# A change to a kernel

A Trainium2 kernel in raw Bass. Each change is traced through the code before it is run; then its result is given, and at the end why.

## The inputs

From the reference program:

~~~python
kernel_name = 'mk_gnn_resnorm_d2_gnn_r8_8ad2d4'
~~~

The reference program's inputs, by name, type and shape:

~~~text
x: float32 [6250, 256]
src: int32 [200000]
dst: int32 [200000]
edge_weight: float32 [200000]
L0_gnn_W: float32 [256, 256]
L1_gnn_Wp: float32 [256, 20]
L1_gnn_bp: float32 [20]
L1_gnn_gp: float32 [20]
L1_gnn_betap: float32 [20]
L1_gnn_Wk: float32 [400, 256]
L1_gnn_bk: float32 [256]
L1_gnn_gk: float32 [256]
L1_gnn_betak: float32 [256]
L1_gnn_We: float32 [512, 1]
L1_gnn_be: float32 [1]
L1_gnn_Wn: float32 [256, 256]
L1_gnn_bn: float32 [256]
L1_gnn_W_ih: float32 [768, 256]
L1_gnn_W_hh: float32 [768, 256]
L1_gnn_b_ih: float32 [768]
L1_gnn_b_hh: float32 [768]
L1_gnn_g_ln: float32 [256]
L1_gnn_beta_ln: float32 [256]
L1_gnn_Wc: float32 [512, 256]
L1_gnn_bc: float32 [256]
L1_gnn_gc: float32 [256]
L1_gnn_betac: float32 [256]
~~~

## The kernel

This version passes the check below. Parts that the changes do not touch are left out, as marked.

~~~python
from contextlib import ExitStack
import concourse.bass as bass
from concourse import mybir
P = 128
D = 256
K = 20
G = 4
GE = G * P
EPS = 1e-5
FAR = 1 << 24
MSG = D + 1
KA = K + 1
# ... lines 13 to 15 left out
BN = 6
KM = BN * KA
RES = P // BN
QN = RES * BN
SG = 16
ST = SG // G
UN = 4
# ... lines 23 to 47 left out
def at(a, i, n=1, step=1):
    if isinstance(i, int):
        return a[:, i * step:i * step + n]
    return a[:, bass.ds(i * step, n)]
# ... lines 52 to 55 left out
def gnn_program(nc, io, V, E, EP):
# ... lines 57 to 68 left out
    NBK = -(-V // BN)
# ... lines 70 to 72 left out
    NS = -(-((E + P * NBK) // P) // (SG * UN)) * UN
    TE = NS * SG
# ... lines 75 to 80 left out
    assert BP == TSR * TSC and RB * RES <= BP and NBK <= RB * RES and TE - SG >= (E + P * NBK) // P
    NA = NT * MSG
    MASKW = -(-NB * ET // 4)
    SPARE = max(MASKW, NA + G * MSG)
    assert E == EP * ET and ET == SL * SC and GP <= P and EP <= P and NB <= P
    with ExitStack() as ctx:
# ... lines 87 to 96 left out
        hist_dram = nc.dram_tensor("hist_dram", [(NS - 1) * QN, 2 * MSG], F32).ap()
        rec_dram = nc.dram_tensor("rec_dram", [E + GE, 4], F32).ap()
        slot_dram = nc.dram_tensor("slot_dram", [EP, ET], F32).ap()
        msg_dram = nc.dram_tensor("msg_dram", [E + GE, MSG], F32).ap()
# ... lines 101 to 106 left out
        ps = ctx.enter_context(nc.psum_tensor("ps", [P, 8, 512], F32))
# ... lines 108 to 126 left out
        before = arena_n[:, SPARE:SPARE + P]
        cmp = arena_n[:, SPARE + P:SPARE + P + NCM * NB].rearrange("p (a b) -> p a b", a=NCM)
        weighed = arena_n[:, SPARE + P + NCM * NB:SPARE + P + 2 * NCM * NB].rearrange("p (a b) -> p a b", a=NCM)
        tail = agg_all[:, 0:G * MSG]
# ... lines 131 to 142 left out
        tile_bk, first_sg, last_t = c(2, NS)[0:SG], c(2, RB), c(2, TSC)[0:TSR]
# ... lines 144 to 163 left out
        acc = c(2, 2 * MSG)
        sums_sb = mark[:, 0:D]
        assert 3 * TE + 4 * MSG <= 6 * ET
# ... lines 167 to 186 left out
        msgs = c(4, G, MSG)
# ... lines 188 to 191 left out
        assert KA * HC <= 4 * G * MSG + 4 * NX
        c = cutter(arena_n)
        feat, m_ring = c(UN, SG, ROW), c(SG, HC)
        prods, prods_t = c(2, G * KM), c(2, 4 * P)
        lgm, e1, cm, cb, cx, ex_c = [c(P) for _ in range(6)]
        hrow = arena_n[:, 0:2 * NA]
        c = cutter(arena_e)
        hgb = c(2, SG, MSG + 1)
        ps_k, ps_c = c(MSG), c(MSG)
# ... lines 201 to 231 left out
        idxs = sb("idxs", [P, UN, SG], I32)
# ... lines 233 to 237 left out
        slot_of, keep = sb("slot_of", [P, NS]), sb("keep", [P, NS])
# ... lines 239 to 245 left out
        iota_sg = sb("iota_sg", [P, NS])
        betak_b, nbetak_b = (sb(n, [P, D]) for n in ("betak_b", "nbetak_b"))
# ... lines 248 to 251 left out
        lgx = sb("lgx", [P, 2, SG])
        mrow, mold = sb("mrow", [P, 2]), sb("mold", [P, 2])
        mgs, mks, dif, fac, fack = (sb(n, [P, 1]) for n in ("mgs", "mks", "dif", "fac", "fack"))
        var, std, rstd = sb("var", [P, 2, SG]), sb("std", [P, 2, SG]), sb("rstd", [P, 2, SG])
# ... lines 256 to 278 left out
        n_lin, n_var, n_std, n_x1, n_xst = (sem("n_" + n) for n in (
            "linear", "variance", "deviation", "x1", "x1_stored"))
# ... lines 281 to 292 left out
        e_feat = [[sem(f"e_rows{u}{q}") for q in range(ST)] for u in range(2)]
        e_mld = [sem(f"e_m_loaded{q}") for q in range(ST)]
        e_idx, e_oh, e_a, e_t, e_at, e_h, e_sq, e_sd, e_rs, e_hg, e_clip = (sem("e_" + n) for n in (
            "indices", "onehots", "products", "turned", "turned_sbuf", "linear", "squares", "deviation", "rstd",
            "copied", "clipped"))
        e_hga = sem("e_copied_by_scalar")
        e_x, e_t1, e_mr, e_e1, e_t2, e_ohx = (sem("e_" + n) for n in (
            "logits", "logits_t", "row_max", "exponentials", "exponentials_t", "weighted_onehots"))
        e_pk, e_pc, e_ps = (sem("e_" + n) for n in (
            "kron_summed", "context_summed", "rows_of_tiles"))
        e_cm, e_t3, e_dif, e_exc, e_t4, e_cx, e_k2, e_acc = (sem("e_" + n) for n in (
            "slot_logits", "slot_logits_t", "differences", "slot_exponentials", "slot_exponentials_t",
            "slot_weights", "slots_summed", "slots_added"))
        e_hist = [sem(f"e_sums_stored{q}") for q in range(2)]
# ... lines 307 to 313 left out
        f_var, f_std, f_cat, f_ct, f_cts, f_lin, f_out, f_st = (sem("f_" + n) for n in (
            "variance", "deviation", "features", "features_t", "features_t_sbuf", "linear", "result", "stored"))
# ... lines 316 to 318 left out
        def last_loop(engine, body, before=None, after=None):
# ... lines 320 to 334 left out
        def tiles_of(engine, tiles, g, n):
            _, v = nc.values_load_multi_w_load_instructions(
                tiles[0:1, bass.ds(g, n)], engines=[engine], min_val=0, max_val=NT - 1,
                skip_runtime_bounds_check_because="the map is clamped to the last tile")
# ... lines 339 to 351 left out
        def past(engine, sem, n):
            if not isinstance(n, int) or n > 0:
                engine.wait_ge(sem, n)
        def own(a):
            return a[:, 0:4 * (GE // 4 + BN)].rearrange("p (s x) -> p s x", s=ST)[:, :, 0:GE // 4].rearrange(
                "p s (j y) -> p s j y", j=G)[:, :, :, 0:BN]
        def own_rows(a):
            return a.rearrange("p (j y) -> p j y", j=G)[:, :, 0:ST * BN].rearrange("p j (s n) -> p s j n", s=ST)
        def turned_tiles(m):
            return (TE - 1 - m) // MP + 1
        def bank_of(i):
            return 2 if i == SG - 1 else 1 + i % 3
        def last_in_bank(i):
            return {0: 4, 1: 2, 2: 4, SG - 1: 2}.get(i, 3)
        def quad(it, k):
            if isinstance(it, int) and it * UN * ST + k < 0:
                return None
            return it * UN + k // ST, (k // ST) % UN, k % ST
        def earlier(it, main, n):
            g, u, _ = main
            return None if isinstance(it, int) and g < n else (g - n, (u - n) % UN)
        block = ctx.enter_context(nc.Block())
        @block.sync
        def _(sp):
# ... lines 376 to 387 left out
            def load_edge_tiles():
                sp.wait_ge(s_mapst, 48 + 80)
                with nc.allow_non_contiguous_dma("maps turned"):
                    sp.dma_start(tile_bk[:, 0, :], tilef_dram[1, 0:TE].rearrange("(g i) -> i g", i=SG)).then_inc(s_tmapld, 16)
                    for n in range(BN):
                        sp.dma_start(first_sg[n:QN:BN, 0, :],
# ... lines 394 to 427 left out
            xv = x_all.rearrange("p (t c) -> p t c", c=MSG)
# ... lines 429 to 439 left out
            sp.sem_inc(s_recs, HEAD)
            with sp.Fori(0, NGM) as it:
                start = first_rows(block_row, it * G, G)
                sp.wait_ge(s_recs, 64 * it + HEAD)
                for j in range(G):
                    sp.dma_start(at(rec_all, it * G + j, 4, 4),
# ... lines 446 to 460 left out
            def store_m(t, node):
                sp.wait_ge(n_ma, 5 * t + 3)
                sp.sem_inc(e_gate, 1)
                sp.wait_ge(n_md, 5 * t + 2)
                sp.sem_inc(e_gate, 1)
# ... lines 466 to 469 left out
                sp.sem_inc(e_gate, 1)
                sp.wait_ge(n_md, 5 * t + 5)
                sp.sem_inc(e_gate, 1)
                sp.wait_ge(n_nb, t + 1)
                sp.sem_inc(e_gate, 1)
                sp.dma_start(rows(m_dram, t)[:, low:KA * HC], arena_e[:, low:KA * HC]).then_inc(n_m1, 16)
                if node is not None:
                    store_row(node)
            def store_x1(t):
                sp.wait_ge(n_x1, t + 1)
                sp.sem_inc(e_gate, 1)
                sp.dma_start(rows(x1_dram, t), x1_sb[:, :]).then_inc(n_xst, 16)
            def store_row(t):
                sp.wait_ge(n_row, t + 1)
                sp.sem_inc(e_gate, 1)
                sp.dma_start(rows(tab_dram, t), row).then_inc(n_st, 16)
            store_x1(0)
            store_x1(1)
            store_row(0)
            with sp.Fori(1, NT - 1) as t:
                store_m(t - 1, t)
            store_m(NT - 2, None)
            store_row(NT - 1)
            store_m(NT - 1, None)
            sp.wait_ge(n_m0, 16 * NT)
# ... lines 495 to 501 stand in the diff
                for u in range(UN):
                    _, row_m = nc.values_load_multi_w_load_instructions(
                        m_row[0:1, bass.ds(it * (UN * SG) + u * SG, SG)], engines=[ENG.SP], min_val=0, max_val=KM * (NBK - 1),
                        skip_runtime_bounds_check_because="the buckets are clamped to their number")
                    for s in range(ST):
                        past(sp, e_h, it * (UN * SG) + (u * SG + (s + 1) * G - SG))
                        sp.sem_inc(e_gate, 1)
                        for i in range(s * G, (s + 1) * G):
                            sp.dma_start(m_ring[0:KM, i, :], m_rows[bass.ds(row_m[i], KM), :]).then_inc(e_mld[s], 16)
                    if not is_zero(it) or u == 3:
                        store_sums(it * UN + (u - 3), u - 3)
            load_m(0)
            with sp.Fori(1, NS // UN) as it:
# ... lines 515 to 522 stand in the diff
            sp.dma_start(raw_w[:, 6:12, :], io["L1_gnn_W_hh"].rearrange("(a p) d -> p a d", p=P)).then_inc(f_w, 16)
            sp.dma_start(wc, io["L1_gnn_Wc"].rearrange("(a p) d -> p a d", p=P)).then_inc(f_w, 16)
            for dst, name in ((gln_b, "g_ln"), (bln_b, "beta_ln"), (gc_b, "gc"), (bc_b, "betac")):
                sp.dma_start(dst, io["L1_gnn_" + name].partition_broadcast(P)).then_inc(f_w, 16)
            sp.dma_start(gk_col[:, 0, :], io["L1_gnn_gk"].rearrange("(c p) -> p c", p=P),
                         allow_slow_non_contiguous=True).then_inc(f_w, 16)
            b_ih, b_hh = (io["L1_gnn_" + n].unsqueeze(0) for n in ("b_ih", "b_hh"))
            sp.dma_start(bias_r[0:1, 0:3 * D], b_ih).then_inc(f_w, 16)
            sp.dma_start(brz_r[0:1, :], b_hh[:, 0:2 * D]).then_inc(f_w, 16)
            sp.dma_start(bias_r[0:1, 3 * D:4 * D], b_hh[:, 2 * D:3 * D]).then_inc(f_w, 16)
            sp.dma_start(bcr_r[0:1, :], io["L1_gnn_bc"].unsqueeze(0)).then_inc(f_w, 16)
            def load_x1(t, q):
                sp.dma_start(xf[q], rows(x1_dram, t)).then_inc(f_x, 16)
            def store(t, n=P):
                sp.wait_ge(f_out, nth(t))
                sp.dma_start(rows(io["out"], t, n), outb[0:n, :]).then_inc(f_st, 16)
            load_x1(0, 0)
            sp.wait_ge(f_x, 16)
            load_x1(1, 1)
# ... lines 542 to 552 left out
        def _(pool):
# ... lines 554 to 574 left out
            step(nc.gpsimd.iota(iota_sg[:, :], [[1, NS]], base=0, channel_multiplier=0,
# ... lines 576 to 585 left out
            step(nc.gpsimd.iota(own_rows(sel[:, :]), [[G, ST], [1, G], [0, BN]], base=0, channel_multiplier=0,
                                allow_small_or_imprecise_dtypes=True))
            step(nc.gpsimd.memset(n_of[:, :], 999.0))
            step(nc.gpsimd.iota(own_rows(n_of[:, :]), [[0, ST], [0, G], [1, BN]], base=0, channel_multiplier=0,
# ... lines 590 to 592 left out
            pool.sem_inc(m_gate, HEAD)
# ... lines 594 to 635 left out
            with pool.If(nc.values_load(moved_i[0:1, 0:1], engines=[ENG.Pool], min_val=0, max_val=E,
                                        skip_runtime_bounds_check_because="a count of edges") > 0):
                count_and_place()
                with pool.Fori(0, SL) as it:
                    nc.gpsimd.tensor_tensor(stage[0:EP, 0:4 * SC], at(recs, it, 4 * SC, 4 * SC), ones[0:EP, 0:4 * SC],
                                            ALU.mult).then_inc(s_stage, 1)
                    nc.gpsimd.tensor_tensor(stage[0:EP, 4 * SC:6 * SC], at(erecs, it, 2 * SC, 2 * SC), ones[0:EP, 0:2 * SC],
                                            ALU.mult).then_inc(s_stage, 1)
                    nc.gpsimd.tensor_tensor(sidx_f, at(slot_f, it, SC, SC), ones[0:EP, 0:SC],
# ... lines 645 to 660 left out
            pool.sem_inc(s_order, 1)
# ... lines 662 to 670 left out
            with pool.Fori(0, NGM // 4) as it:
                for u in range(4):
                    pool.wait_ge(m_loc, nth(it * 4 + u))
                    pool.wait_ge(m_msg, nth((it * 4 + u) * 4 + 3, HEAD))
                    pool.sem_inc(m_gate, 1)
# ... lines 676 to 683 left out
            pool.wait_ge(n_nb, NT)
            def gather_rows(it):
                for u in range(UN):
                    g = it * UN + u
                    pool.wait_ge(e_idx, g + 1)
                    for i in range(SG):
                        if i % G == 0:
                            past(pool, e_pc, (g - UN) * SG + i + G)
                            past(pool, e_a, (g - 2) * ST + i // G + 1)
                            pool.sem_inc(e_gate, 1)
                        nc.gpsimd.indirect_dma_start(
                            out=feat[:, u, i, :], out_offset=None, in_=tab_dram,
                            in_offset=bass.IndirectOffsetOnAxis(ap=idxs[:, u, i:i + 1].bitcast(U32), axis=0),
                        ).then_inc(e_feat[u % 2][i // G], 16)
            gather_rows(0)
            with pool.Fori(1, NS // UN) as it:
                gather_rows(it)
            for u in range(2):
                for q in range(ST):
# ... lines 703 to 711 stand in the diff
                nc.gpsimd.indirect_dma_start(
                    out=hrow[:, 2 * MSG * t:2 * MSG * (t + 1)], out_offset=None, in_=hist_dram,
                    in_offset=bass.IndirectOffsetOnAxis(ap=sums_i[:, t:t + 1].bitcast(U32), axis=0),
                ).then_inc(f_h[t % 2], 16)
        @block.scalar
        def _(act):
            step = Chain(act, act_steps)
            act.wait_ge(s_wzero, 1)
            L1 = "L1_gnn_"
            act.dma_start(bk_b[:, :], io[L1 + "bk"].partition_broadcast(P)).then_inc(s_wt, 16)
            act.dma_start(wt_b[:, 0:D], io[L1 + "bn"].partition_broadcast(P)).then_inc(s_wt, 16)
            act.dma_start(wt_b[:, D:D + 1], io[L1 + "be"].partition_broadcast(P)).then_inc(s_wt, 16)
            act.dma_start(wt_b[:, PS0:PS0 + K], io[L1 + "bp"].partition_broadcast(P)).then_inc(s_wt, 16)
            act.dma_start(gk_b[:, :], io[L1 + "gk"].partition_broadcast(P)).then_inc(s_wt, 16)
            for dst, name in ((betak_b, "betak"), (gp_b, "gp"), (betap_b, "betap")):
                act.dma_start(dst[:, :], io[L1 + name].partition_broadcast(P)).then_inc(s_wt, 16)
            def count_sides(k, b):
                past(act, s_side, b + k * NB)
                nc.scalar.activation(apart, (dst_bk, src_bk)[k], ACT.Sign, bias=at(bk_edge[0:EP, :], b),
                                     accum_out=at(sides[0:EP, k, :], b)).then_inc(s_side, 1)
            def mask_bucket(b, q):
                past(act, s_prod, b - 1)
                act.wait_ge(s_side, b + 2 * NB)
                step(nc.scalar.activation(apart, src_bk, ACT.Abs, bias=at(bk_no[0:EP, :], b)))
# ... lines 736 to 766 left out
            act.sem_inc(m_msg, HEAD)
# ... lines 768 to 790 left out
            def sums_rows(t):
                past(act, n_at, t)
                nc.scalar.activation(sums_sb, at(agg_all, t, D, MSG), ACT.Copy).then_inc(n_sums, 1)
# ... lines 794 to 833 left out
            def evacuate(q):
                g, u, s = q
                n = g * ST + s
# ... lines 837 to 839 left out
            def square(q, j):
                g, u, s = q
                i = s * G + j
                t = g * SG + i
# ... lines 844 to 848 left out
                                     accum_out=var[:, u % 2, i:i + 1]).then_inc(e_sq, 1)
            def copied(q):
                g, u, s = q
                i = s * G + GD
                past(act, e_pk, (g - 2) * SG + (i + 1))
                nc.scalar.activation(hgb[:, u % 2, i, 0:HC], ps[:, bank_of(i), 0:HC], ACT.Copy).then_inc(e_hga, 1)
            def deviations(g, b):
                act.wait_ge(e_sq, (g + 1) * SG)
                past(act, e_rs, g - 1)
                nc.scalar.activation(std[:, b, :], var[:, b, :], ACT.Sqrt, bias=eps_c[:, :]).then_inc(e_sd, 1)
            def exponentials(g, b):
                act.wait_ge(e_mr, g + 1)
                past(act, e_t2, g)
                nc.scalar.activation(e1, ps[:, 6, 0:P], ACT.Exp, scale=-1.0, bias=mrow[:, b:b + 1]).then_inc(e_e1, 1)
            def slot_exponentials(g, b):
                act.wait_ge(e_dif, g + 1)
                nc.scalar.activation(fac[0:QN, :], dif[0:QN, :], ACT.Exp)
                past(act, e_t4, g)
                nc.scalar.activation(ex_c[0:QN, :], ps[0:QN, 6, 0:P], ACT.Exp, scale=-1.0,
# ... lines 868 to 878 stand in the diff
                    main, turned = quad(it, k - 2), quad(it, k - 1)
                    if main is None:
                        if turned is not None:
                            evacuate(turned)
                            square(turned, 0)
                        continue
                    g, u, s = main
                    one, two = earlier(it, main, 1), earlier(it, main, 2)
                    evacuate(turned)
                    square(main, 1)
                    if s == 0 and one is not None:
                        deviations(one[0], one[1] % 2)
                    if s == 1 and two is not None:
                        kron_rows(two[0])
                    if s == 2 and two is not None:
                        context_rows(two[0])
                    square(main, 2)
                    if s == 1 and two is not None:
                        slot_exponentials(two[0], two[1] % 2)
                    if s == 2 and one is not None:
                        exponentials(one[0], one[1] % 2)
                    square(main, 3)
                    square(turned, 0)
                    copied(main)
            edge_functions(0)
            with act.Fori(1, NS // UN) as it:
                edge_functions(it)
            context_rows(NS - 3)
            exponentials(NS - 2, (NS - 2) % 2)
            kron_rows(NS - 2)
            slot_exponentials(NS - 2, (NS - 2) % 2)
            context_rows(NS - 2)
# ... lines 911 to 942 left out
        def _(dve):
# ... lines 944 to 946 left out
            tt, ts, stt = nc.vector.tensor_tensor, nc.vector.tensor_scalar, nc.vector.scalar_tensor_tensor
# ... lines 948 to 954 left out
            def count_buckets():
# ... lines 956 to 972 left out
                def digits_of(b, q):
                    past(dve, s_hist, b - 1)
                    tt(oh_lo[0:EP, q], at(lo_f, b, SC, SC).unsqueeze(2).broadcast_to([EP, SC, LO]),
                       iota[0:EP, 0:LO].unsqueeze(1).broadcast_to([EP, SC, LO]), ALU.is_equal)
                    tt(oh_hi[0:EP, q], at(hi_f, b, SC, SC).unsqueeze(2).broadcast_to([EP, SC, HI]),
# ... lines 978 to 989 left out
            def map_buckets():
# ... lines 991 to 1010 left out
                for m in range(MP):
                    step(ts(tjunk[0], tend, at(tix, m), 0.0, ALU.is_le, ALU.add, accum_out=at(tbk, m)))
                    step(stt(out=tjunk[1], in0=tend, scalar=at(tix, m), in1=short_b, op0=ALU.is_le, op1=ALU.mult,
                             accum_out=at(tblock, m)))
# ... lines 1015 to 1022 left out
            def turns(x, k):
                step(ts(x[:, 1], x[:, 0], float(QN - BN) / 2, 1.0 / QN, ALU.subtract, ALU.mult))
                step(ts(x[:, 1], x[:, 1], ROUND, ROUND, ALU.add, ALU.subtract))
                return stt(out=x[:, 0], in0=x[:, 1], scalar=-float(QN), in1=x[:, 0], op0=ALU.mult, op1=ALU.add)
            def map_slots():
                dve.wait_ge(s_tmapld, 16 * (BN + 2))
                turns(tile_bk, 0).then_inc(s_spread, 1)
                step(nc.vector.tensor_copy(first_i[0:QN, :], first_sg[0:QN, 0, :]))
                step(ts(first_i[0:QN, :], first_i[0:QN, :], 4, None, ALU.arith_shift_right))
                step(nc.vector.tensor_copy(first_sg[0:QN, 1, :], first_i[0:QN, :]))
                step(nc.vector.memset(keep[:, :], 0.0))
                for m in range(RB):
                    step(stt(out=keep[0:QN, :], in0=iota_sg[0:QN, :], scalar=first_sg[0:QN, 1, m:m + 1], in1=keep[0:QN, :],
                             op0=ALU.is_equal, op1=ALU.add))
                step(ts(keep[0:QN, :], keep[0:QN, :], -1.0, 1.0, ALU.mult, ALU.add))
# ... lines 1038 to 1042 left out
                step(stt(out=last_t[:, 1, :], in0=last_t[:, 1, :], scalar=float(QN), in1=turn6[:, 0], op0=ALU.mult, op1=ALU.add))
# ... lines 1044 to 1047 left out
                step(ts(slot_of[:, :], ps[:, 6, 0:NS], gap[:, :], None, ALU.add))
# ... lines 1049 to 1055 left out
            dve.sem_inc(s_const, 1)
            count_buckets()
            map_buckets()
            for k in range(2):
# ... lines 1060 to 1070 left out
                step(stt(out=base[0:EP, :], in0=base[0:EP, :], scalar=-1.0, in1=ps[0:EP, 5, 0:NB],
# ... lines 1072 to 1085 left out
                step(stt(out=short, in0=gsz, scalar=-float(size), in1=total[:, 0:NB],
# ... lines 1087 to 1089 left out
                step(stt(out=sum_k, in0=group_no[0:n, :], scalar=float(size), in1=sum_k,
# ... lines 1091 to 1100 left out
            with dve.Fori(0, NB // 2) as it:
                step.loop(held, it, 2)
                for q in range(2):
                    m = mask[q]
                    dve.wait_ge(s_side, nth(it * 2 + q, 2 * NB))
                    step(nc.vector.tensor_tensor_scan(scan[q], one_row, m, at(base[0:EP, :], it * 2 + q),
# ... lines 1107 to 1113 left out
            nc.vector.memset(x_all[:, (NT - 1) * MSG:NT * MSG], 0.0).then_inc(s_tail, 1)
# ... lines 1115 to 1144 left out
            def prepare_messages(it):
                step.loop(held, it, 28)
                for u in range(4):
# ... lines 1148 to 1153 left out
                    step(move(recq[:, u, :], at(rec_all, g, 16, 16)))
                    local, there = rec(u)[:, :, 1], rec(u)[:, :, 3]
                    step(stt(out=local, in0=at(block_left, g, G, G), scalar=slot_end[:, :], in1=local,
# ... lines 1157 to 1188 left out
            step(ts(nbetak_b[:, :], betak_b[:, :], -1.0, None, ALU.mult))
# ... lines 1190 to 1197 left out
            def mask_pads(g, u):
                local = msgs[:, u, :, D]
                step(stt(out=local, in0=slot128[:, :], scalar=at(left, g), in1=local,
# ... lines 1201 to 1204 left out
            dve.sem_inc(a_add, HEAD)
            with dve.Fori(0, NG // 4) as it:
                step.loop(held, it, 4)
                nt = tiles_of(ENG.DVE, tile_of, it * 4, 4)
                for u in range(4):
# ... lines 1210 to 1216 left out
                    tt(at(agg_all, nt[u], D, MSG), at(agg_all, nt[u], D, MSG), ps[:, q, 0:D], ALU.add).then_inc(a_add, 1)
# ... lines 1218 to 1241 left out
            def residual(t):
                dve.wait_ge(n_lin, t + 1)
                step(stt(out=y_sb[:, :], in0=ps[:, 2, 0:D], scalar=0.0, in1=at(x_all, t, D, MSG),
# ... lines 1245 to 1297 left out
            node_stage(0, None, None)
            node_stage(1, 0, None)
            held = step.done - PERN
            with dve.Fori(1, NT - 1) as t:
                step.loop(held, t, PERN)
                node_stage(t + 1, t, t - 1)
            step.loop_ended(held, NT - 1, PERN)
            node_stage(None, NT - 1, NT - 2)
            node_stage(None, None, NT - 1)
            dve.wait_ge(n_row, NT)
            dve.wait_ge(n_st, 16 * NT)
            dve.wait_ge(n_xst, 16 * NT)
            step(nc.vector.memset(oh[:, :, :], 0.0))
            step(nc.vector.memset(ohx[:, :, :], 0.0))
            step(nc.vector.memset(lgm, 0.0))
            dve.wait_ge(n_m0, 16 * NT)
            dve.wait_ge(n_m1, 16 * NT)
            step(nc.vector.memset(hgb[:, :, :, HC:HC + 1], 1.0))
            step(nc.vector.memset(mold[:, :], 0.0))
# ... lines 1317 to 1322 stand in the diff
            def onehots(g, u):
                past(dve, e_pk, (g - 3) * SG)
                tt(own(oh[:, u, :]),
                   local_of[:, bass.ds(g * SG, SG)].rearrange("p (s j) -> p s j", s=ST).unsqueeze(3).broadcast_to([P, ST, G, BN]),
                   iota[:, 0:BN].unsqueeze(1).unsqueeze(1).broadcast_to([P, ST, G, BN]), ALU.is_equal).then_inc(e_oh, 1)
            def products(q, it):
                g, u, s = q
                n = g * ST + s
                dve.wait_ge(e_oh, g + 1)
                dve.wait_ge(e_feat[u % 2][s], it * (32 * G) + 16 * G * (u // 2 + 1))
                past(dve, e_t, n - 1)
                tt(prods[:, s % 2, :].rearrange("p (j n a) -> p j n a", j=G, n=BN),
                   feat[:, u, s * G:(s + 1) * G, PS0:PS0 + KA].unsqueeze(2).broadcast_to([P, G, BN, KA]),
                   oh[:, u, s * P:(s + 1) * P].rearrange("p (j y) -> p j y", j=G)[:, :, s * BN:(s + 1) * BN]
                   .unsqueeze(3).broadcast_to([P, G, BN, KA]), ALU.mult).then_inc(e_a, 1)
            def copied(q, j):
                g, u, s = q
                i = s * G + j
                dve.wait_ge(e_sq, g * SG + (i + 1))
                if j == 0:
                    past(dve, e_pk, (g - 2) * SG + (i + G))
                nc.vector.tensor_copy(hgb[:, u % 2, i, 0:HC], ps[:, bank_of(i), 0:HC]).then_inc(e_hg, 1)
            def all_copied(g):
                dve.wait_ge(e_hg, (g + 1) * (ST * GD))
                dve.wait_ge(e_hga, (g + 1) * ST)
            def logits(g, u):
# ... lines 1349 to 1351 left out
                past(dve, e_t1, g)
                tt(own_rows(lgm), lgx[:, 1, :].rearrange("p (s j) -> p s j", s=ST).unsqueeze(3).broadcast_to([P, ST, G, BN]),
                   own(oh[:, u, :]), ALU.mult).then_inc(e_x, 1)
            def row_max(g, u):
                dve.wait_ge(e_t1, g + 1)
                nc.vector.tensor_reduce(mrow[:, u % 2:u % 2 + 1], ps[:, 6, 0:P], AX_X, ALU.min).then_inc(e_mr, 1)
            def weighted_onehots(g, u):
                dve.wait_ge(e_t2, g + 1)
                past(dve, e_pc, (g - 1) * SG)
                tt(own(ohx[:, u % 2, :]), own_rows(ps[:, 7, 0:P]), own(oh[:, u, :]), ALU.mult).then_inc(e_ohx, 1)
                dve.wait_ge(e_mr, g + 1)
                past(dve, e_t3, g)
                ts(cm[:, 0:QN], iota[:, 0:QN], at(slot_of, g), mrow[:, u % 2:u % 2 + 1],
                   ALU.is_equal, ALU.mult).then_inc(e_cm, 1)
            def slot_max(g, u):
                dve.wait_ge(e_t3, g + 1)
                new, old = mold[0:QN, u % 2:u % 2 + 1], mold[0:QN, 1 - u % 2:2 - u % 2]
                step(nc.vector.tensor_reduce(mgs[0:QN, :], ps[0:QN, 6, 0:P], AX_X, ALU.min))
                step(tt(mks[0:QN, :], old, at(keep[0:QN, :], g), ALU.mult))
# ... lines 1371 to 1391 stand in the diff
                    all_copied(g)
# ... lines 1393 to 1399 stand in the diff
                past(dve, e_clip, (g - 1) * SG)
                nc.vector.reciprocal(rstd[:, u % 2, :], std[:, u % 2, :]).then_inc(e_rs, 1)
            def edge_stages(it):
                for k in range(UN * ST):
                    here, main = quad(it, k), quad(it, k - 2)
                    if here[2] == 0:
                        take_indices(here[0] + 3, (here[1] + 3) % UN)
                        onehots(here[0], here[1])
                    if main is None:
                        products(here, it)
                        continue
                    g, u, s = main
                    one, two, three = (earlier(it, main, n) for n in (1, 2, 3))
# ... lines 1413 to 1419 stand in the diff
                        row_max(*one)
                    products(here, it)
# ... lines 1422 to 1427 stand in the diff
                        if s == 0:
                            reciprocals(*one)
# ... lines 1430 to 1441 stand in the diff
            step.loop_ended(held - PERE, NS // UN, PERE)
            last = NS - 2
            row_max(last, last % UN)
# ... lines 1445 to 1457 stand in the diff
            for c in range(2):
                step(ts(wc[:, 2 + c, :], wc[:, 2 + c, :], gk_col[:, 1, c:c + 1], None, ALU.mult))
            tt(bias_r[0:1, 0:2 * D], bias_r[0:1, 0:2 * D], brz_r[0:1, :], ALU.add).then_inc(f_bias, 1)
            def last_norm(out, src, var, std, i):
                norm_stats(src, var)
                return normalize(out, src, std, nth(i))
            def sums_at(t, lo):
                return hrow[:, 2 * MSG * t + lo:2 * MSG * t + lo + MSG] if isinstance(t, int) else \
                    hrow[:, bass.ds(t * (2 * MSG) + lo, MSG)]
            def context_of(t, q):
                att = sums_at(t, MSG)
                dve.wait_ge(f_h[q], t * 8 + (16 - 8 * q))
                step(ts(st[:, 10:11], att[:, D:MSG], 1e-30, None, ALU.max))
                step(nc.vector.reciprocal(st[:, 11:12], st[:, 10:11]))
                if not is_zero(t):
                    dve.wait_ge(f_t, nth(t - 1))
                ts(ctx_f, att[:, 0:D], st[:, 11:12], 0.0, ALU.mult, ALU.max).then_inc(f_pre, 1)
            def features(t, q):
                ksum, gates_n = sums_at(t, 0), ps[:, 2 + 4 * q, :]
# ... lines 1477 to 1483 left out
                step(stt(out=cat[:, D:2 * D], in0=betak_b[:, :], scalar=ksum[:, D:MSG], in1=ksum[:, 0:D],
# ... lines 1485 to 1493 left out
            def result(t, q):
# ... lines 1495 to 1498 left out
                step(stt(out=yb, in0=ya, scalar=0.0, in1=xr[q], op0=ALU.max, op1=ALU.add))
# ... lines 1500 to 1527 left out
        def _(pe):
            mm = nc.tensor.matmul
# ... lines 1530 to 1533 left out
            pe.sem_inc(s_psum, HEAD)
            def total_buckets(k):
                pe.wait_ge(s_counted, k + 1)
                pe.wait_ge(s_map, k)
                mm(ps[:, 4, 0:NB], ones[0:EP, :], cnt[0:EP, :], start=True, stop=True)
                mm(ps[0:EP, 5, 0:NB], before[0:EP, 0:EP], cnt[0:EP, :], start=True, stop=True).then_inc(s_totals, 1)
            def count_digits(b, q, first=False, last=False):
                pe.wait_ge(s_lo, b + 1)
                for c in range(4):
                    ins = mm(ps[:, 6, 0:4 * HI], oh_lo[0:EP, q, 4 * c:4 * c + 4, :].rearrange("p c l -> p (c l)"),
                             oh_hi[0:EP, q, 4 * c:4 * c + 4, :].rearrange("p c l -> p (c l)"),
                             start=(first and c == 0), stop=(last and c == 3))
# ... lines 1546 to 1552 left out
            count_digits(SL - 1, 1, last=True)
            pe.wait_ge(s_spread, 1)
            flat = spread.rearrange("p h l -> p (h l)")
            for i in range(-(-BP // 512)):
                n = min(512, BP - 512 * i)
                ins = mm(ps[:, i, 0:n], ones[:, :], flat[:, 512 * i:512 * i + n], start=True, stop=True)
# ... lines 1559 to 1561 left out
            mm(ps[:, 6, 0:NS], sel[0:SG, :], tile_bk[:, 0, :], start=True, stop=True)
            mm(ps[:, 7, 0:1], n_of[0:1, :], ones[0:1, 0:1], start=True, stop=True).then_inc(s_bsums, 1)
            total_buckets(1)
            pe.wait_ge(s_bsums, 1)
            def add_product(b, q, first=False, last=False):
                pe.wait_ge(s_prod, nth(b))
                for i in range(-(-ET // 512)):
                    n = min(512, ET - 512 * i)
                    ins = mm(ps[0:EP, i, 0:n], ident[0:EP, 0:EP], prod[q][:, i * 512:i * 512 + n],
                             start=first, stop=last)
# ... lines 1572 to 1578 left out
            add_product(NB - 1, 1, last=True)
            pe.wait_ge(s_moved, 1)
            mm(ps[:, 4, 0:1], ones[0:EP, :], moved[0:EP, :], start=True, stop=True).then_inc(s_moved, 1)
# ... lines 1582 to 1599 left out
            pe.sem_inc(m_oht, HEAD)
            with pe.Fori(0, NGM // 4) as it:
                nt = tiles_of(ENG.PE, block_tile, it * (4 * G), 4 * G)
                for u in range(4):
# ... lines 1604 to 1609 left out
                    for j in range(G):
                        pe.wait_ge(m_msg, nth((g - 1) * 4 + j, HEAD))
                        mm(ps[:, 2 + j, 0:D], oh_t[:, q, j * P:(j + 1) * P], at(x_all, nt[u * G + j], D, MSG),
                           start=True, stop=True).then_inc(m_x, 1)
            pe.sem_inc(a_sum, HEAD)
            with pe.Fori(0, NG // 4) as it:
                for u in range(4):
# ... lines 1617 to 1619 left out
                    for j in range(G):
                        ins = mm(ps[:, q, 0:D], oh[:, q, j * P:(j + 1) * P], msgs[:, u, j, 0:D],
# ... lines 1622 to 1626 left out
            def m_part(t, u):
# ... lines 1628 to 1632 left out
                mm(ps[:, 4 + u % 4, :], pj_t[lo:lo + K, :], wk[lo:lo + K, u // 4, :, :].rearrange("p h d -> p (h d)"),
# ... lines 1634 to 1651 left out
            def sums_linear(t):
                pe.wait_ge(n_ats, t + 1)
                past(pe, n_var, t)
                for c in range(2):
                    ins = mm(ps[:, 2, 0:D], tr2[:, 0, c * P:(c + 1) * P], w0_t[:, c * D:(c + 1) * D],
                             start=(c == 0), stop=(c == 1))
                ins.then_inc(n_lin, 1)
            def table_products(t):
                pe.wait_ge(n_xts, t + 1)
                past(pe, n_hv, t)
                for c in range(2):
                    ins = mm(ps[:, 3, 0:ROW], tr2[:, 1, c * P:(c + 1) * P], wt[:, c, :],
# ... lines 1664 to 1689 left out
            def turn_products(q):
                g, u, s = q
                n = g * ST + s
# ... lines 1693 to 1697 left out
            def linear(q, j):
                g, u, s = q
                i = s * G + j
                t = g * SG + i
                if j == 0:
                    pe.wait_ge(e_at, g * ST + s + 1)
                    pe.wait_ge(e_mld[s], 16 * G * (g + 1))
                quads, r = divmod(i - last_in_bank(i), G)
                if r < GD:
                    past(pe, e_hg, g * (ST * GD) + (quads * GD + r + 1))
                else:
                    past(pe, e_hga, g * ST + (quads + 1))
                mm(ps[:, bank_of(i), 0:HC], prods_t[0:KM, s % 2, j * P:(j + 1) * P], m_ring[0:KM, i, :],
                   start=True, stop=True).then_inc(e_h, 1)
            def sum_kron(g, u, s):
                if s == 0:
                    past(pe, e_ps, 2 * g - 1)
                for j in range(G):
                    i = s * G + j
                    pe.wait_ge(e_clip, g * SG + (i + 1))
                    mm(ps[32 * j:32 * (j + 1), 4, 0:MSG], oh[:, u, 32 * i:32 * (i + 1)], hgb[:, u % 2, i, 1:1 + MSG],
                       start=(s == 0), stop=(s == ST - 1)).then_inc(e_pk, 1)
            def sum_context(g, u, s):
                if s == 0:
                    pe.wait_ge(e_ohx, g + 1)
                    past(pe, e_ps, 2 * g)
                for j in range(G):
                    i = s * G + j
                    mm(ps[32 * j:32 * (j + 1), 5, 0:MSG], ohx[:, u % 2, 32 * i:32 * (i + 1)], feat[:, u, i, 0:MSG],
                       start=(s == 0), stop=(s == ST - 1)).then_inc(e_pc, 1)
            def turn_logits(g):
                pe.wait_ge(e_x, g + 1)
                past(pe, e_exc, g)
                turn(ps[:, 6, 0:P], lgm).then_inc(e_t1, 1)
# ... lines 1732 to 1754 stand in the diff
                if s == 0 and two is not None:
                    turn_slot_logits(two[0])
                    sum_kron(*two, ST - 1)
                    sum_context(*two, 2)
                    sum_context(*two, 3)
                if s > 0 and one is not None:
                    sum_kron(*one, s - 1)
                if s == 1 and one is not None:
                    turn_logits(one[0])
                if s == 3:
                    if one is not None:
# ... lines 1766 to 1772 stand in the diff
                    if main is not None:
                        linear(main, 1)
                    if turned is not None:
# ... lines 1776 to 1787 stand in the diff
                        softmax_products(it, main)
            pe.wait_ge(n_ma, 5 * NT)
            pe.wait_ge(n_md, 5 * NT)
            edge_products(0)
# ... lines 1792 to 1812 stand in the diff
                    ins = turn(ps[:, b, r * P:(r + 1) * P], raw_w[:, 6 * (b // 3) + o, c * P:(c + 1) * P])
                ins.then_inc(f_wp, 1)
            pe.wait_ge(f_ws, 6)
            pe.wait_ge(f_bias, 1)
            def turn_inputs(t, q):
                pe.wait_ge(f_pre, nth(t))
                pe.wait_ge(f_x, 16 * (t + 1))
                past(pe, f_ts, t)
                for c in range(2):
                    turn(ps[:, 0, c * P:(c + 1) * P], ctx_f[:, c * P:(c + 1) * P])
                for c in range(2):
                    ins = turn(ps[:, 0, (2 + c) * P:(3 + c) * P], xf[q][:, c * P:(c + 1) * P])
                ins.then_inc(f_t, 1)
            def gate_products(t, q):
                rz_ps, n_ps = ps[:, 1 + 4 * q, :], ps[:, 2 + 4 * q, :]
                pe.wait_ge(f_ts, nth(t))
                mm(rz_ps, ones[0:1, :], bias_r[0:1, 0:2 * D], start=True, stop=False)
                for x, w in ((0, wih_t), (2, whh_t)):
                    for c in range(2):
                        mm(rz_ps, tr4[:, (x + c) * P:(x + c + 1) * P], w[:, c * 3 * D:c * 3 * D + 2 * D],
                           start=False, stop=(x == 2 and c == 1))
                mm(n_ps, ones[0:1, :], bias_r[0:1, 2 * D:4 * D], start=True, stop=False)
                for x, w in ((0, wih_t), (2, whh_t)):
                    for c in range(2):
                        ins = mm(n_ps[:, x * P:x * P + D], tr4[:, (x + c) * P:(x + c + 1) * P],
# ... lines 1838 to 1845 left out
            def final_products(t, q):
                pe.wait_ge(f_cts, nth(t))
                out = ps[:, 4 + 3 * q, 0:D]
                mm(out, ones[0:1, :], bcr_r[0:1, :], start=True, stop=False)
                for c in range(4):
                    ins = mm(out, cat_t[:, c * P:(c + 1) * P], wc[:, c, :], start=False, stop=(c == 3))
# ... lines 1852 to 1867 left out
def kernel(**inputs):
# ... lines 1869 to 1878 left out
    V, E = inputs["x"].shape[0], inputs["src"].shape[0]
# ... lines 1880 to 1883 left out
~~~

## The check

Each version is built for the chip and then run in the instruction-level simulator with its race detector on. The run must end, and the outputs must be finite and agree with the reference within bounds. A version can fail by a data race, a semaphore race, a deadlock, NaN or inf, wrong values, a read of memory that it has not written, or a refusal by the build. The simulator fills memory that was never written with NaN and refuses most reads of bytes that still belong to an earlier tile.

## Change 1, to the kernel above

~~~diff
--- before.py
+++ after.py
@@ -495,7 +495,7 @@
             sp.wait_ge(n_m1, 16 * NT)
             sp.wait_ge(s_rowld, 112)
             def store_sums(g, u):
-                sp.wait_ge(e_acc, g + 1)
+                sp.wait_ge(e_acc, 2 * g + 2)
                 sp.sem_inc(e_gate, 1)
                 sp.dma_start(hist_dram[bass.ds(g * QN, QN), :], acc[0:QN, u % 2, :]).then_inc(e_hist[u % 2], 16)
             def load_m(it):
@@ -515,8 +515,8 @@
                 load_m(it)
             store_sums(NS - 3, NS - 3)
             store_sums(NS - 2, NS - 2)
-            sp.wait_ge(e_hist[0], 16 * (NS // 2))
-            sp.wait_ge(e_hist[1], 16 * (NS // 2 - 1))
+            sp.wait_ge(e_hist[0], 16 * (NS // 2) + 16)
+            sp.wait_ge(e_hist[1], 16 * (NS // 2 - 1) + 16)
             for q in range(ST):
                 sp.wait_ge(e_mld[q], 16 * G * NS)
             sp.dma_start(raw_w[:, 0:6, :], io["L1_gnn_W_ih"].rearrange("(a p) d -> p a d", p=P)).then_inc(f_w, 16)
@@ -703,9 +703,9 @@
                     pool.wait_ge(e_feat[u][q], 16 * G * (NS // 2))
             for q in range(ST):
                 pool.wait_ge(e_mld[q], 16 * G * NS)
-            pool.wait_ge(e_hist[0], 16 * (NS // 2))
-            pool.wait_ge(e_hist[1], 16 * (NS // 2 - 1))
-            pool.wait_ge(e_acc, NS - 1)
+            pool.wait_ge(e_hist[0], 16 * (NS // 2) + 16)
+            pool.wait_ge(e_hist[1], 16 * (NS // 2 - 1) + 16)
+            pool.wait_ge(e_acc, 2 * (NS - 1))
             for t in range(NT):
                 if t >= 2:
                     pool.wait_ge(f_h[t % 2], 16 * (t // 2))
@@ -868,11 +868,11 @@
                                      bias=mold[0:QN, b:b + 1]).then_inc(e_exc, 1)
             def context_rows(g):
                 act.wait_ge(e_pc, (g + 1) * SG)
-                past(act, e_k2, g)
+                past(act, e_k2, 2 * g)
                 nc.scalar.activation(ps_c, ps[:, 5, 0:MSG], ACT.Copy).then_inc(e_ps, 1)
             def kron_rows(g):
                 act.wait_ge(e_pk, (g + 1) * SG)
-                past(act, e_k2, g)
+                past(act, e_k2, 2 * g - 1)
                 nc.scalar.activation(ps_k, ps[:, 4, 0:MSG], ACT.Copy).then_inc(e_ps, 1)
             def edge_functions(it):
                 for k in range(UN * ST):
@@ -1317,6 +1317,8 @@
             dve.wait_ge(s_tsrc, MP)
             dve.wait_ge(s_tloc, MP)
             step(nc.vector.memset(acc[:, :, :], 0.0))
+            floor = ps[:, 7, P:P + D]
+            step(nc.vector.tensor_copy(floor, nbetak_b[:, :]))
             every = arena_r[:, 0:2 * TE].bitcast(I32)
             def take_indices(g, u):
                 nc.vector.tensor_copy(idxs[:, u, :], every[:, bass.ds(g * SG, SG)]).then_inc(e_idx, 1)
@@ -1371,21 +1373,24 @@
                 step(tt(new, mks[0:QN, :], mgs[0:QN, :], ALU.min))
                 tt(dif[0:QN, :], new, mks[0:QN, :], ALU.subtract).then_inc(e_dif, 1)
             def slot_weights(g):
-                past(dve, e_k2, g)
+                past(dve, e_k2, 2 * g)
                 step(ts(cb[:, 0:QN], iota[:, 0:QN], at(slot_of, g), None, ALU.is_equal))
                 dve.wait_ge(e_exc, g + 1)
                 step(tt(fack[0:QN, :], fac[0:QN, :], at(keep[0:QN, :], g), ALU.mult))
                 dve.wait_ge(e_t4, g + 1)
                 stt(out=cx[:, 0:QN], in0=iota[:, 0:QN], scalar=at(slot_of, g), in1=ps[:, 7, 0:QN],
                     op0=ALU.is_equal, op1=ALU.mult).then_inc(e_cx, 1)
-            def add_slots(g, b, rounds):
-                dve.wait_ge(e_k2, g + 1)
-                past(dve, e_hist[b], rounds * 16)
-                past(dve, e_acc, g)
-                step(stt(out=acc[0:QN, b, 0:MSG], in0=acc[0:QN, 1 - b, 0:MSG], scalar=at(keep[0:QN, :], g),
-                         in1=ps[0:QN, 6, P:P + MSG], op0=ALU.mult, op1=ALU.add))
+            def add_kron(g, b, rounds):
+                dve.wait_ge(e_k2, 2 * g + 1)
+                dve.wait_ge(e_hist[b], rounds * 16 + 16)
+                past(dve, e_acc, 2 * g)
+                stt(out=acc[0:QN, b, 0:MSG], in0=acc[0:QN, 1 - b, 0:MSG], scalar=at(keep[0:QN, :], g),
+                    in1=ps[0:QN, 6, P:P + MSG], op0=ALU.mult, op1=ALU.add).then_inc(e_acc, 1)
+            def add_context(g, b):
+                dve.wait_ge(e_k2, 2 * g + 2)
+                past(dve, e_acc, 2 * g)
                 stt(out=acc[0:QN, b, MSG:2 * MSG], in0=acc[0:QN, 1 - b, MSG:2 * MSG], scalar=fack[0:QN, :],
-                    in1=ps[0:QN, 7, P:P + MSG], op0=ALU.mult, op1=ALU.add).then_inc(e_acc, 1)
+                    in1=ps[0:QN, 6, P:P + MSG], op0=ALU.mult, op1=ALU.add).then_inc(e_acc, 1)
             def clipped(g, u, s):
                 if s == 0:
                     dve.wait_ge(e_rs, g + 1)
@@ -1393,7 +1398,7 @@
                 for j in range(G):
                     i = s * G + j
                     h = hgb[:, u % 2, i, 1:HC]
-                    stt(out=h, in0=h, scalar=rstd[:, u % 2, i:i + 1], in1=nbetak_b[:, :],
+                    stt(out=h, in0=h, scalar=rstd[:, u % 2, i:i + 1], in1=floor,
                         op0=ALU.mult, op1=ALU.max).then_inc(e_clip, 1)
             def reciprocals(g, u):
                 dve.wait_ge(e_sd, g + 1)
@@ -1413,7 +1418,7 @@
                     copied(main, 0)
                     copied(main, 1)
                     if s == 0 and three is not None:
-                        add_slots(three[0], three[1] % 2, it * 2 + (u - 3) // 2)
+                        add_context(three[0], three[1] % 2)
                     if s == 1 and two is not None:
                         slot_max(*two)
                     if s == 2 and one is not None:
@@ -1422,6 +1427,8 @@
                     copied(main, 2)
                     if s == 3 and one is not None:
                         weighted_onehots(*one)
+                    if s == 3 and two is not None:
+                        add_kron(two[0], two[1] % 2, it * 2 + ((k - 2) // ST - 2) // 2)
                     if s == 2 and two is not None:
                         slot_weights(two[0])
                     if one is not None:
@@ -1430,12 +1437,14 @@
                         clipped(*one, s)
                     if s == 0 and one is not None:
                         logits(*one)
+            for b in range(2):
+                dve.sem_inc(e_hist[b], 16)
             take_indices(0, 0)
             take_indices(1, 1)
             take_indices(2, 2)
             edge_stages(0)
             held = step.done
-            PERE = UN * 8
+            PERE = UN * 7
             with dve.Fori(1, NS // UN) as it:
                 step.loop(held - PERE, it, PERE)
                 edge_stages(it)
@@ -1445,13 +1454,15 @@
             slot_weights(last - 1)
             clipped(last, last % UN, 2)
             weighted_onehots(last, last % UN)
+            add_kron(last - 1, (last - 1) % 2, (last - 1) // 2)
             clipped(last, last % UN, 3)
-            add_slots(last - 1, (last - 1) % 2, (last - 1) // 2)
+            add_context(last - 1, (last - 1) % 2)
             slot_max(last, last % UN)
             slot_weights(last)
-            add_slots(last, last % 2, last // 2)
+            add_kron(last, last % 2, last // 2)
+            add_context(last, last % 2)
             dve.wait_ge(f_w, 16 * 12)
-            dve.wait_ge(e_acc, NS - 1)
+            dve.wait_ge(e_acc, 2 * (NS - 1))
             step(ts(gk_col[:, 1, :], gk_col[:, 0, :], -1.0, None, ALU.mult))
             step(tt(gk_col[:, 1, :], gk_col[:, 1, :], gk_col[:, 0, :], ALU.max))
             step(ts(gk_col[:, 1, :], gk_col[:, 1, :], TINY, None, ALU.max))
@@ -1732,23 +1743,27 @@
             def turn_exponentials(g):
                 pe.wait_ge(e_e1, g + 1)
                 past(pe, e_cx, g)
+                pe.wait_ge(e_clip, g * SG + 3 * G)
                 turn(ps[:, 7, 0:P], e1).then_inc(e_t2, 1)
             def turn_slot_logits(g):
                 pe.wait_ge(e_cm, g + 1)
-                past(pe, e_acc, g)
+                past(pe, e_acc, 2 * g)
                 turn(ps[0:QN, 6, 0:P], cm[:, 0:QN]).then_inc(e_t3, 1)
-            def turn_slot_exponentials(g):
+            def turn_slot_exponentials(g, clips):
                 pe.wait_ge(e_exc, g + 1)
-                past(pe, e_acc, g)
+                pe.wait_ge(e_clip, clips)
                 nc.tensor.transpose(ps[:, 7, 0:QN], ex_c[0:QN, :], ident[0:QN, 0:QN]).then_inc(e_t4, 1)
-            def sum_slots(g, next_too):
+            def sum_kron_slots(g, next_too):
                 if next_too:
                     pe.wait_ge(e_e1, g + 2)
-                    pe.wait_ge(e_ohx, g + 2)
+                past(pe, e_acc, 2 * g)
                 pe.wait_ge(e_cx, g + 1)
+                pe.wait_ge(e_ps, 2 * g + 1)
+                mm(ps[0:QN, 6, P:P + MSG], cb[:, 0:QN], ps_k, start=True, stop=True).then_inc(e_k2, 1)
+            def sum_context_slots(g):
+                pe.wait_ge(e_acc, 2 * g + 1)
                 pe.wait_ge(e_ps, 2 * g + 2)
-                mm(ps[0:QN, 6, P:P + MSG], cb[:, 0:QN], ps_k, start=True, stop=True)
-                mm(ps[0:QN, 7, P:P + MSG], cx[:, 0:QN], ps_c, start=True, stop=True).then_inc(e_k2, 1)
+                mm(ps[0:QN, 6, P:P + MSG], cx[:, 0:QN], ps_c, start=True, stop=True).then_inc(e_k2, 1)
             def softmax_products(it, main):
                 g, u, s = main
                 one, two = earlier(it, main, 1), earlier(it, main, 2)
@@ -1766,7 +1781,7 @@
                         sum_context(*one, 0)
                         sum_context(*one, 1)
                     if two is not None:
-                        sum_slots(two[0], one is not None)
+                        sum_context_slots(two[0])
             def edge_products(it):
                 for k in range(UN * ST):
                     turned, main = quad(it, k - 1), quad(it, k - 2)
@@ -1776,12 +1791,14 @@
                         turn_products(turned)
                     if main is not None:
                         one, two = earlier(it, main, 1), earlier(it, main, 2)
+                        linear(main, 2)
+                        linear(main, 3)
                         if main[2] == 2 and two is not None:
-                            turn_slot_exponentials(two[0])
+                            turn_slot_exponentials(two[0], one[0] * SG + 2 * G)
                         if main[2] == 3 and one is not None:
                             turn_exponentials(one[0])
-                        linear(main, 2)
-                        linear(main, 3)
+                        if main[2] == 3 and two is not None:
+                            sum_kron_slots(two[0], True)
                     if turned is not None:
                         linear(turned, 0)
                     if main is not None:
@@ -1792,21 +1809,23 @@
             with pe.Fori(1, NS // UN) as it:
                 edge_products(it)
             last = NS - 2
-            turn_slot_exponentials(last - 1)
+            turn_slot_exponentials(last - 1, last * SG + 2 * G)
             sum_kron(last, last % UN, 1)
             turn_exponentials(last)
+            sum_kron_slots(last - 1, True)
             sum_kron(last, last % UN, 2)
             sum_context(last, last % UN, 0)
             sum_context(last, last % UN, 1)
-            sum_slots(last - 1, True)
+            sum_context_slots(last - 1)
             turn_slot_logits(last)
             sum_kron(last, last % UN, 3)
             sum_context(last, last % UN, 2)
             sum_context(last, last % UN, 3)
-            turn_slot_exponentials(last)
-            sum_slots(last, False)
+            turn_slot_exponentials(last, (last + 1) * SG)
+            sum_kron_slots(last, False)
+            sum_context_slots(last)
             pe.wait_ge(f_w, 16 * 12)
-            pe.wait_ge(e_acc, NS - 1)
+            pe.wait_ge(e_acc, 2 * (NS - 1))
             for b in range(6):
                 for r in range(4):
                     c, o = divmod((b % 3) * 4 + r, 6)
~~~

### Trace

**Step 1. Hunks in order.**
- SP `store_sums`: `e_acc` target becomes 2g+2. The final `e_hist` targets gain 16.
- Pool: the same final targets, with `e_acc` at 2(NS-1).
- ACT `context_rows` and `kron_rows`: `e_k2` targets 2g and 2g-1.
- DVE setup: new `floor` = ps bank 7, columns 128..383, copied from `nbetak_b`.
- DVE `slot_weights`: `e_k2` target 2g. `add_slots` is split into `add_kron` and `add_context`, both reading bank 6, columns 128..384.
- DVE `clipped`: in1 is now `floor`.
- DVE schedule: `add_kron(two)` at s=3, `add_context(three)` at s=0, `e_hist` preloaded by 16, PERE 28, tail reordered.
- PE: both slot sums now target bank 6. Clip waits are added to the two turns into bank 7. `linear(main, 2)` and `linear(main, 3)` move ahead of those turns. The tail is rewritten.

**Step 2. Is `floor` legal and filled?** The `stt` has in0 in SBUF (`hgb`) and in1 in PSUM, and the Trainium skill's PSUM page allows VectorE one PSUM tensor input. It is fp32, 256 columns ending at 384, inside the bank. The copy is wrapped in `step`. Bank 7 was last used by `m_part` (4+u%4). DVE waits `n_m0` and `n_m1` at 16*NT before the copy, and those stores follow the `n_ma` and `n_md` waits, so the old accesses are over. In the edge phase, later writes to bank 7 are `turn(ps[:, 7, 0:P], e1)` and the transpose to 0:QN, both below column 128. A start flag clears bits and leaves data, so `floor` keeps its values.

**Step 3. Do PE writes to bank 7 meet DVE reads of `floor`?** The skill's PSUM page makes any two-engine overlap on one bank and quadrant an error, so each direction needs an edge.
Take main=(5,s), one=4, two=3.
- `turn_slot_exponentials(3)` at s=2 waits `e_clip >= 4*16+8`, which covers `clipped(4,0)` and `clipped(4,1)`. DVE runs `slot_weights(3)`, which waits `e_t4 >= 4`, before `clipped(4,2)`.
- `turn_exponentials(4)` at s=3 waits `e_clip >= 4*16+12`, so `clipped(4,2)` has ended. DVE then runs `weighted_onehots(4)`, waiting `e_t2 >= 5`, before `clipped(4,3)`.
- `clipped(5,0)` comes later on DVE than that wait.

On the first trip one=0 has no two. `turn_exponentials(0)` waits 12 clips, which `clipped(0,0..2)` at main 1 supply. Both directions are closed.

**Step 4. The removed `e_ohx` wait.** It kept the old bank 7 sum away from `weighted_onehots`. The next write to 0:P is now `turn_slot_exponentials(g+1)`, whose clip count lies after `weighted_onehots(g+1)` in DVE's strict FIFO. The old `e_acc` wait there gives way to the same count. `turn_exponentials(g+1)` also waits `e_cx >= g+1`, so `slot_weights(g)` has read columns 0:QN. Nothing is uncovered.

**Step 5. Bank 6 with two sums in one place.** For g=3 at main=(5,3), `sum_kron_slots` waits `e_e1 >= 5`, so ACT's `exponentials(4)` is done, and `row_max(4)` before it through `e_mr`. It also waits `e_acc >= 6`, meaning `add_context(2)` is done. `e_k2` becomes 7, `add_kron(3)` reads and makes `e_acc` 7. `sum_context_slots(3)` waits `e_acc >= 7`, overwrites, and makes `e_k2` 8. `add_context(3)` at main=(6,0) waits 8 and makes `e_acc` 8. `turn_slot_logits(4)` waits `e_acc >= 8` before writing the bank. ACT's `slot_exponentials(4)` follows `e_dif` from `slot_max(4)`, behind `add_context(3)` on DVE. `turn_logits(5)` needs `e_exc >= 5`, later again. No pair remains unordered.

**Step 6. SBUF operands of the sums.** `ps_k` is overwritten by `kron_rows(g)` after `e_k2 >= 2g-1`, the kron sum of g-1. For g=0 the target is -1 and `past` skips it. `ps_c` uses 2g, the context sum of g-1. Reads wait `e_ps` at 2g+1 and 2g+2, matching ACT's order of kron at s=1 and context at s=2. `cb` and `cx` are rewritten after `e_k2 >= 2g`. `fack` is rewritten by `slot_weights(g+1)` at s=2, after `add_context(g)` at s=0. These counts agree.

**Step 7. `acc` and `e_hist`.** `rounds` should be g//2 with g=two. At it=1, k=1: main=3, two=1, and 2+(-1-2)//2 = 0, correct. At k=5: main=4, two=2, 2+(-2)//2 = 1, correct. At it=0, k=13: main=2, two=0, giving 0. The wait is then 16, met by the preload on the same engine. Can a store's increments meet it instead? The first store waits `e_acc >= 2`, which needs `add_kron(0)` past that wait, so no. The second store of a parity also needs the first complete. `add_context` writes the same half after `add_kron` passed `e_hist`. Both adds wait `e_acc >= 2g`, so the g-1 halves are visible, and the store waits for both. Final totals: NS/2 even stores and NS/2-1 odd, plus the preload, match the targets. The skill's DMA page asks for a semaphore at 0 on first DMA use. The preload departs from that, but 16 is a whole increment and is ordered before the first store, so the arithmetic holds. `s_recs` is likewise headed by `sp.sem_inc(s_recs, HEAD)`, though its DMA increments are left out.

**Step 8. Deadlock in a middle trip.** At s=3, PE does `linear` 2 and 3, then `turn_exponentials(one)`, `sum_kron_slots(two)`, `linear(turned, 0)`, then the softmax part. `linear(main,3)` with i=15 follows i=13 and needs `copied(main,1)`, which DVE does before `weighted_onehots`. i=14 follows i=11 and needs ACT's copy at s=2, already earlier. DVE's `copied(main,2)` needs `linear(main,2)`, now ahead of the turn. `add_kron` needs `sum_kron_slots`, whose `e_cx` came at s=2. `sum_context_slots` needs `add_kron`, whose predecessors on DVE need only earlier PE work. At s=2 the turn needs `e_exc` from ACT s=1 and clips from DVE s=1. On SP, `add_kron(g-2)` at main g needs store g-4, issued after the loads of g-1 once `e_acc` at main g-1 arrives. No cycle appears.

**Step 9. Tail, last=NS-2.** The loop ends at main=(NS-1,1), with `clipped(last,0)` and `clipped(last,1)` done. PE's turn of last-1 needs exactly those. `turn_exponentials(last)` needs `clipped(last,2)`, which DVE issues after `slot_weights(last-1)`. `add_kron(last-1)` follows `weighted_onehots(last)` and frees `sum_context_slots(last-1)`. `turn_slot_logits(last)` needs `add_context(last-1)`. The last turn waits (last+1)*SG clips, all issued. `sum_kron_slots(last, False)` has `e_cx >= last+1`, which follows `e_t4` and `e_exc`, so ACT's read of bank 6 has ended. Final `e_acc` is 2(NS-1).

**Step 10. Chain count.** One `step` left per group (the kron `stt`), so 8 becomes 7, and `add_context` has none. PERE = UN*7 agrees. The body of `Chain` is left out.

**Step 11. Weighing.** No printed line yields a fault. The riskiest new access is the read of `floor` in bank 7 beside PE's turns. It is closed by `pe.wait_ge(e_clip, ...)` one way and by the `e_t4` and `e_t2` waits the other. The residual risk is the DVE preload of a DMA semaphore. The forecast is a pass.

Verdict before the run: it passes the check (chance of passing: 84 in 100).

### Result

The version passed the check. It also gave the right result on a Trainium2 chip.

## Why change 1 passed

A near version deadlocked:

~~~text
DeadlockException: Deadlock detected!
simulate(): machine quiescent with 5 timeline(s) still parked — deadlock:
  Core 0: DVE waits for SP, SP waits for DVE.
  The program has branches, so an instruction said to be still to come may never run.
  Core 0: DVE is stuck at I-6074 (EventSemaphore, just before kernel.py:1387): e_sums_stored1 (Sem229) is 0 and must be >= 32. SP I-1000 (DMACopy, kernel.py:500) would add 16, but comes 2 instructions after I-993, where SP is stuck; 2 more instructions would add to it.
[cut]
~~~

From that version to this one:

~~~diff
--- before.py
+++ after.py
@@ -516,6 +516,6 @@
             store_sums(NS - 3, NS - 3)
             store_sums(NS - 2, NS - 2)
-            sp.wait_ge(e_hist[0], 16 * (NS // 2))
-            sp.wait_ge(e_hist[1], 16 * (NS // 2 - 1))
+            sp.wait_ge(e_hist[0], 16 * (NS // 2) + 16)
+            sp.wait_ge(e_hist[1], 16 * (NS // 2 - 1) + 16)
             for q in range(ST):
                 sp.wait_ge(e_mld[q], 16 * G * NS)
@@ -704,6 +704,6 @@
             for q in range(ST):
                 pool.wait_ge(e_mld[q], 16 * G * NS)
-            pool.wait_ge(e_hist[0], 16 * (NS // 2))
-            pool.wait_ge(e_hist[1], 16 * (NS // 2 - 1))
+            pool.wait_ge(e_hist[0], 16 * (NS // 2) + 16)
+            pool.wait_ge(e_hist[1], 16 * (NS // 2 - 1) + 16)
             pool.wait_ge(e_acc, 2 * (NS - 1))
             for t in range(NT):
@@ -1383,5 +1383,5 @@
             def add_kron(g, b, rounds):
                 dve.wait_ge(e_k2, 2 * g + 1)
-                past(dve, e_hist[b], rounds * 16)
+                dve.wait_ge(e_hist[b], rounds * 16 + 16)
                 past(dve, e_acc, 2 * g)
                 stt(out=acc[0:QN, b, 0:MSG], in0=acc[0:QN, 1 - b, 0:MSG], scalar=at(keep[0:QN, :], g),
@@ -1429,5 +1429,5 @@
                         weighted_onehots(*one)
                     if s == 3 and two is not None:
-                        add_kron(two[0], two[1] % 2, it * 2 + (u - 2) // 2)
+                        add_kron(two[0], two[1] % 2, it * 2 + ((k - 2) // ST - 2) // 2)
                     if s == 2 and two is not None:
                         slot_weights(two[0])
@@ -1438,4 +1438,6 @@
                     if s == 0 and one is not None:
                         logits(*one)
+            for b in range(2):
+                dve.sem_inc(e_hist[b], 16)
             take_indices(0, 0)
             take_indices(1, 1)
~~~

The easiest place to break was the reuse of `acc` by `add_kron`. It must wait for the store of g-2 in its half, so its count must be g//2, with g taken from `two`.

In the near version the count was `it * 2 + (u - 2) // 2`, with u from `main`. In the loop's first trip at k=1, `main` is group 3 (u=3, s=3) and `two` is group 1. The count came to 2 + 0 = 2 where 0 was due. DVE then asked `e_hist[1]` for 32 before any odd store could exist. The message prints this: `e_sums_stored1` is 0 and must be >= 32. The first odd store needs both adds of group 1, and those stood behind that wait. The message names SP as waiting for DVE; that its wait is the one in `store_sums` is likely.

Now `(k - 2) // ST - 2` keeps the -1 that the modulo in `quad` had turned into 3. For k = 1, 5, 9, 13 at it=1 it gives 0, 1, 1, 2 for groups 1, 2, 3, 4, which is g//2 each time.

The added 16 in the waits is matched by `dve.sem_inc(e_hist[b], 16)` and by the raised final totals. Why it was added is not shown; likely it keeps the loop's wait value above zero. This explanation rests on the code and the message.

The trace in hindsight. The forecast was right. Step 7 decided it: it recomputed the new count at it=1, k=1 and k=5, the first being the exact trip where the near version stuck, and it tied each store to both adds. Step 2 leaned partly on left-out lines for the earlier use of bank 7, and step 10 on the unseen body of `Chain`; the pass bears both out. The doubt over the preload is settled for this run: the skill's DMA page says a DMA semaphore must be 0 at first use, yet the simulator accepted 16 and the chip gave the right result. That does not void the page's rule in general.

To carry over. When a stage moves within a software-pipelined loop, recompute its completion counts from the group it works on, at the loop's first trip, where a group index taken modulo the unroll wraps from -1 to 3.
